# A change to a kernel

A Trainium2 kernel in raw Bass. Each change is traced through the code before it is run; then its result is given, and at the end why.

## The inputs

The reference program's inputs, by name, type and shape:

~~~text
L0_attn_a_x: float32 [16, 512, 256]
L0_attn_a_Wq: float32 [256, 256]
L0_attn_a_bq: float32 [256]
L0_attn_a_Wk: float32 [256, 256]
L0_attn_a_bk: float32 [256]
L0_attn_a_Wv: float32 [256, 256]
L0_attn_a_bv: float32 [256]
L0_attn_a_phase_bias: float32 [256]
L0_attn_b_hormone_vectors: float32 [2, 64]
L0_attn_b_norm_w: float32 [256]
L0_attn_b_in_proj_w: float32 [256, 1024]
L0_attn_b_conv_w: float32 [512, 4]
L0_attn_b_conv_b: float32 [512]
L0_attn_b_x_proj_w: float32 [512, 96]
L0_attn_b_dt_proj_w: float32 [64, 512]
L0_attn_b_dt_proj_b: float32 [512]
L0_attn_b_A_log: float32 [512, 16]
L0_attn_b_D: float32 [512]
L0_attn_b_out_proj_w: float32 [512, 256]
L0_ffn_expert_weights: float32 [2048, 2]
L0_ffn_expert_indices: int32 [2048, 2]
L0_ffn_w1_A: float32 [512, 256]
L0_ffn_w1_B: float32 [512, 1024]
L0_ffn_w2_A: float32 [512, 1024]
L0_ffn_w2_B: float32 [512, 256]
~~~

## The kernel

This version passes the check below. Parts that the changes do not touch are left out, as marked.

~~~python
import concourse.bass as bass
from concourse import mybir
from contextlib import ExitStack
import math
import numpy as np
F32 = mybir.dt.float32
I32 = mybir.dt.int32
F32R = mybir.dt.float32r
ALU = mybir.AluOpType
ACT = mybir.ActivationFunctionType
P = 128
EPS = 1e-5
# ... lines 13 to 25 left out
def run_steps(eng, emit, items, ahead, after=0):
# ... lines 27 to 34 left out
def attention(nc, x, wqkT, wvT, bqk, bv, phase, inv_wl, ident, x1):
    NB, S, D = x.shape
    TT, KT = S // P, D // P
    NF = 2 * KT
# ... lines 39 to 42 left out
    with ExitStack() as ctx:
        def sb(name, shape, dt=F32):
            return ctx.enter_context(nc.sbuf_tensor("a_" + name, shape, dt))
        def sem(name):
            return ctx.enter_context(nc.semaphore("a_" + name))
        w_qk = sb("w_qk", [P, KT, 2 * D])
        w_v = sb("w_v", [P, KT, D])
        b_v = sb("b_v", [P, D])
        id_sb = sb("ident", [P, P])
# ... lines 52 to 59 left out
        xT = [sb(f"xT{h}", [P, KT, S]) for h in range(2)]
# ... lines 61 to 66 left out
        theta = sb("theta", [P, NF, S])
        turns = sb("turns", [P, NF, S])
        rest = sb("rest", [P, NF, S])
        sin_in = sb("sin_in", [P, NF, S])
        cos_in = sb("cos_in", [P, NF, S])
        sin_f = [sb(f"sin_f{h}", [P, NF, S]) for h in range(2)]
        cos_f = [sb(f"cos_f{h}", [P, NF, S]) for h in range(2)]
        vals = [sb(f"vals{h}", [P, TT, D + 1]) for h in range(2)]
        probs = [sb(f"probs{h}", [P, TT, S]) for h in range(2)]
# ... lines 76 to 105 left out
        def _(sp):
            sp.dma_start(id_sb[:, :], ident).then_inc(w_loaded, 16)
            sp.dma_start(w_qk[:, :, :], wqkT.rearrange("(k p) e -> p k e", p=P)).then_inc(w_loaded, 16)
            sp.dma_start(w_v[:, :, :], wvT.rearrange("(k p) e -> p k e", p=P)).then_inc(w_loaded, 16)
            sp.dma_start(b_v[:, :], bv.to_broadcast([P, D])).then_inc(w_loaded, 16)
# ... lines 111 to 142 left out
        def _(dve):
# ... lines 144 to 147 left out
            nc.vector.tensor_tensor(shift[:, :], bqk_c[:, :], wl_c[:, :], ALU.mult).then_inc(shift_set, 1)
            dve.wait_ge(shift_set, 4)
            nc.vector.tensor_tensor(shift[:, :], shift[:, :], ph_c[:, :], ALU.add).then_inc(shift_set, 1)
            def emit(st):
                if st.has(2):
# ... lines 153 to 156 left out
                    for k in range(KT):
                        dve.wait_ge(xT_full, KT * b + k + 1)
                        nc.vector.tensor_copy(xT[h][:, k, :], ps_t[k][:, :]).then_inc(xT_copied, 1)
                if st.has(1):
# ... lines 161 to 163 left out
                    for v in range(2):
                        dve.wait_ge(ring_full[v], 3 * b + 3)
                        nc.vector.tensor_tensor(vals[h][:, 2 * v:2 * v + 2, 0:D],
                                                ring[v][:, :].rearrange("p (t d) -> p t d", d=D),
                                                b_v[:, :].unsqueeze(1).to_broadcast([P, 2, D]),
                                                ALU.add).then_inc(ring_free[v], 1)
                    for r in range(2):
                        dve.wait_ge(ring_free[r], 3 * b + 2)
                    nc.vector.tensor_scalar(turns[:, :, :], theta[:, :, :], 1.0 / (2.0 * math.pi), MAGIC,
                                            ALU.mult, ALU.add).then_inc(reduced, 1)
# ... lines 174 to 177 left out
                    nc.vector.scalar_tensor_tensor(out=rest[:, :, :], in0=turns[:, :, :], scalar=-C1,
                                                   in1=theta[:, :, :], op0=ALU.mult,
                                                   op1=ALU.add).then_inc(reduced, 1)
                    dve.wait_ge(reduced, 5 * b + 3)
                    nc.vector.scalar_tensor_tensor(out=rest[:, :, :], in0=turns[:, :, :], scalar=-C2,
                                                   in1=rest[:, :, :], op0=ALU.mult,
                                                   op1=ALU.add).then_inc(reduced, 1)
# ... lines 185 to 188 left out
                if st.has(3):
# ... lines 190 to 198 left out
                    nc.vector.tensor_scalar(var_eps[h][:, :], mv[h][:, :, 1], EPS, None,
                                            ALU.add).then_inc(var_done, 1)
                if st.has(0):
# ... lines 202 to 205 left out
                    for t in range(TT):
# ... lines 207 to 210 left out
                        ins = nc.vector.scalar_tensor_tensor(out=xout[h][:, t, :], in0=ps_o[r][:, 0:D],
                                                             scalar=rden[:, t:t + 1], in1=xres[h][:, t, :],
                                                             op0=ALU.mult, op1=ALU.add)
                        ins.then_inc(out_free[r], 1)
                if st.has(3):
                    h, n, b = st.half(3), st.turn(3), st.item(3)
                    dve.wait_ge(rstd_done, b + 1)
                    if st.reuses(3):
                        dve.wait_ge(xT_full, KT * (b - 1))
                    for t in range(TT):
                        ins = nc.vector.tensor_scalar(xn[h][:, t, :], xin[h][:, t, :], mv[h][:, t, 0:1],
                                                      rstd[h][:, t:t + 1], ALU.subtract, ALU.mult)
# ... lines 223 to 225 left out
        def _(act):
            act.wait_ge(shift_set, 5)
            def emit(st):
                if st.has(1):
                    b = st.item(1)
                    act.wait_ge(reduced, 5 * b)
                    for f in range(NF):
                        r = f % 2
                        act.wait_ge(ring_full[r], 3 * b + f // 2 + 1)
                        nc.scalar.activation(theta[:, f, :], ring[r][:, :], ACT.Identity,
                                             bias=shift[:, f:f + 1], scale=wl_c[:, f:f + 1])\
                            .then_inc(ring_free[r], 1)
                if st.has(0):
# ... lines 239 to 241 left out
                    for t in range(TT):
                        act.wait_ge(sim_full, TT * b + t + 1)
                        nc.scalar.activation(probs[h][:, t, :], ps_s[t % 2][:, :], ACT.Exp,
                                             scale=1.0 / math.sqrt(D)).then_inc(probs_ready, 1)
                if st.has(1):
# ... lines 247 to 253 left out
                    nc.scalar.activation(cos_f[h][:, :, :], cos_in[:, :, :], ACT.Sin, bias=half_pi[:, 0:1],
                                         scale=-1.0).then_inc(trig_in_used, 1)
            run_steps(act, emit, NB, 3)
        @block.tensor
        def _(pe):
            pe.wait_ge(w_loaded, 7 * 16)
            def take(st, use):
                r = use % 2
                pe.wait_ge(ring_free[r], 3 * st.item(1) + use // 2)
                return r
            def emit(st):
                if st.has(2):
                    h, b = st.half(2), st.item(2)
                    pe.wait_ge(xn_ready, TT * (b + 1))
                    for k in range(KT):
                        if st.has(1):
                            pe.wait_ge(xT_copied, KT * (b - 1) + k + 1)
                        for t in range(TT):
                            ins = nc.tensor.transpose(ps_t[k][:, t * P:(t + 1) * P],
                                                      xn[h][:, t, k * P:(k + 1) * P], id_sb[:, :])
                        ins.then_inc(xT_full, 1)
                if st.has(1):
                    h, b = st.half(1), st.item(1)
                    pe.wait_ge(xT_copied, KT * (b + 1))
                    for f in range(NF):
                        r = take(st, f)
                        for k in range(KT):
                            ins = nc.tensor.matmul(ring[r][:, :], w_qk[:, k, f * P:(f + 1) * P], xT[h][:, k, :],
                                                   start=(k == 0), stop=(k == KT - 1))
                        ins.then_inc(ring_full[r], 1)
                    for v in range(2):
                        r = take(st, NF + v)
                        for u in range(2):
                            t = 2 * v + u
                            for k in range(KT):
                                ins = nc.tensor.matmul(ring[r][:, u * D:(u + 1) * D],
                                                       xT[h][:, k, t * P:(t + 1) * P], w_v[:, k, :],
                                                       start=(k == 0), stop=(k == KT - 1))
                        ins.then_inc(ring_full[r], 1)
                if st.has(0):
                    h, n, b = st.half(0), st.turn(0), st.item(0)
                    pe.wait_ge(trig_in_used, 3 * b + 3)
                    for t in range(TT):
                        if t >= 2:
                            pe.wait_ge(probs_ready, TT * b + t - 1)
                        for m, feats in enumerate((cos_f[h], sin_f[h])):
                            for k in range(KT):
                                ins = nc.tensor.matmul(ps_s[t % 2][:, :], feats[:, KT + k, t * P:(t + 1) * P],
                                                       feats[:, k, :], start=(m == 0 and k == 0),
                                                       stop=(m == 1 and k == KT - 1))
# ... lines 304 to 315 left out
def expert_ffn(nc, tag, x, weights, indices, experts, w1aT, w1b, w2aT, w2b, ident):
    D = x.shape[2]
    TOK, TOPK = weights.shape
    ER, FF = w1b.shape
    E = experts.shape[1]
    R = ER // E
    GRP = 512
    NG, TT, KT = TOK // GRP, GRP // P, D // P
# ... lines 324 to 328 left out
    with ExitStack() as ctx:
        def sb(name, shape, dt=F32, stage=None):
            return (stage or ctx).enter_context(nc.sbuf_tensor(tag + name, shape, dt))
        def sem(name):
            return ctx.enter_context(nc.semaphore(tag + name))
        x_all = sb("x_all", [P, NT, D])
        xT_all = sb("xT_all", [P, KT, TOK])
        gate_all = sb("gate_all", [P, PAIRS, TOK])
        w_1a = sb("w_1a", [P, KT, E, 2, R])
# ... lines 338 to 344 left out
        T_BANK = [ps_up[0][:, k, :] for k in range(KT)]
# ... lines 346 to 373 left out
        with ExitStack() as one:
            id_sb = sb("ident", [P, P], stage=one)
# ... lines 376 to 391 left out
            def _(sp):
# ... lines 393 to 399 left out
                sp.dma_start(id_sb[:, :], ident).then_inc(w_loaded, 16)
# ... lines 401 to 407 left out
                for half in range(2):
                    for k in range(KT):
# ... lines 410 to 421 left out
            def _(dve):
# ... lines 423 to 431 left out
                nc.vector.tensor_scalar(var_eps[:, :], mv[:, :, 1], EPS, None, ALU.add).then_inc(var_done, 1)
# ... lines 433 to 435 left out
                for k in range(TOPK):
                    nc.vector.tensor_tensor(hit[k][:, :, :], ex_sb[:, :].unsqueeze(1).to_broadcast([P, NT, E]),
                                            g_f[:, :, k:k + 1].to_broadcast([P, NT, E]),
                                            ALU.is_equal).then_inc(gate_steps, 1)
                dve.wait_ge(gate_steps, 1 + TOPK)
                for k in range(TOPK):
                    nc.vector.tensor_tensor(hit[k][:, :, :], hit[k][:, :, :],
                                            g_w[:, :, k:k + 1].to_broadcast([P, NT, E]),
                                            ALU.mult).then_inc(gate_steps, 1)
                dve.wait_ge(gate_steps, 1 + 2 * TOPK)
                nc.vector.tensor_tensor(gate[:, :, :], hit[0][:, :, :], hit[1][:, :, :],
                                        ALU.add).then_inc(gate_steps, 1)
                dve.wait_ge(gate_steps, 2 + 2 * TOPK)
                dve.wait_ge(rstd_done, 1)
                for g in range(NG):
                    if g:
                        dve.wait_ge(xT_full, g)
                    for t in range(TT):
                        n = g * TT + t
                        ins = nc.vector.tensor_scalar(xn[:, t, :], x_all[:, n, :], mv[:, n, 0:1],
                                                      rstd[:, n:n + 1], ALU.subtract, ALU.mult)
# ... lines 457 to 459 left out
                    nc.vector.tensor_copy(gate_x[:, :, :, :], gate[:, g * TT:(g + 1) * TT, :].unsqueeze(3)
                                          .to_broadcast([P, TT, E, R])).then_inc(gate_x_ready, 1)
                    dve.wait_ge(w_high, g + 1)
                    pair = slice(2 * g, 2 * g + 2)
                    nc.vector.tensor_tensor(w_lo[:, pair, :], raw[g % 2][:, :, :], w_hi[:, pair, :].bitcast(F32),
                                            ALU.subtract).then_inc(w_low, 1)
            @block.scalar
            def _(act):
                for g in range(NG):
                    act.wait_ge(raw_loaded[g % 2], 32 * (g // 2 + 1))
                    nc.scalar.activation(w_hi[:, 2 * g:2 * g + 2, :], raw[g % 2][:, :, :], ACT.Copy)\
                        .then_inc(w_high, 1)
                    act.wait_ge(xT_full, g + 1)
                    for k in range(KT):
                        nc.scalar.activation(xT_all[:, k, g * GRP:(g + 1) * GRP], T_BANK[k],
                                             ACT.Copy).then_inc(xT_ready, 1)
                    for p in range(PAIRS):
                        act.wait_ge(gate_full, PAIRS * g + p + 1)
                        nc.scalar.activation(gate_all[:, p, g * GRP:(g + 1) * GRP], G_BANK[p],
                                             ACT.Copy).then_inc(gate_copied, 1)
            @block.tensor
            def _(pe):
                pe.wait_ge(w_loaded, 4 * 16)
                for g in range(NG):
                    pe.wait_ge(xn_ready, g + 1)
                    if g:
                        pe.wait_ge(xT_ready, KT * g)
                    for k in range(KT):
                        for t in range(TT):
                            ins = nc.tensor.transpose(T_BANK[k][:, t * P:(t + 1) * P],
                                                      xn[:, t, k * P:(k + 1) * P], id_sb[:, :])
                    ins.then_inc(xT_full, 1)
                    pe.wait_ge(gate_x_ready, g + 1)
                    for p in range(PAIRS):
                        if g:
                            pe.wait_ge(gate_copied, PAIRS * (g - 1) + p + 1)
                        for t in range(TT):
                            ins = nc.tensor.matmul(G_BANK[p][:, t * P:(t + 1) * P],
                                                   gate_x[:, t, 2 * p:2 * p + 2, :].rearrange("p e r -> p (e r)"),
                                                   id_sb[:, :], start=True, stop=True)
                        ins.then_inc(gate_full, 1)
        with ExitStack() as two:
# ... lines 502 to 515 left out
            def _(dve):
                dve.sem_inc(gelu_done, UB)
                dve.sem_inc(down_done, UB)
                dve.sem_inc(c_ready, 1)
                dve.sem_inc(y_ready, 2)
                dve.sem_inc(a_ready, 1)
                dve.sem_inc(stored, 16)
# ... lines 523 to 527 left out
                with dve.Fori(0, NG) as g:
                    low(g, 0)
                    low(g, 1)
                    for p in range(PAIRS):
# ... lines 532 to 537 left out
                        nc.vector.tensor_tensor(c_sb[:, p, :], ps_c[:, :], gate_all[:, p, bass.ds(g * GRP, GRP)],
                                                ALU.mult).then_inc(c_ready, 1)
                    dve.wait_ge(stored, 16 * g + 16)
                    for t in range(TT):
                        dve.wait_ge(y_full, TT * g + t + 1 + TT)
                        nc.vector.tensor_tensor(x_new[:, t, :], Y_BANK[t % 2],
                                                x_all[:, bass.ds(g * TT + t, 1), :].rearrange("p a d -> p (a d)"),
                                                ALU.add).then_inc(y_ready, 1)
            @block.scalar
            def _(act):
                def high(g, n):
                    act.wait_ge(a_full, E * g + n + 1)
                    act.wait_ge(up_done, UPS * g + FT * (n // 2 - 1) + UPS)
                    nc.scalar.activation(a_split[n // 2 % 2][:, n % 2, :], ps_y[:, :], ACT.Copy)\
# ... lines 552 to 563 left out
            def _(pe):
                pe.sem_inc(up_done, UPS)
                pe.sem_inc(y_full, TT)
                pe.wait_ge(w2_loaded, 6 * 16)
                def ranks(g, n):
# ... lines 569 to 571 left out
                    for k in range(KT):
                        ins = nc.tensor.matmul(ps_y[:, :], w_1a[:, k, n, :, :].rearrange("p h r -> p (h r)"),
                                               xT_all[:, k, bass.ds(g * GRP, GRP)],
                                               start=(k == 0), stop=(k == KT - 1))
# ... lines 576 to 607 left out
                        down(g, k)
                        if k // FT < PAIRS - 1 and k % FT in (0, 3):
                            ranks(g, 2 * (k // FT) + 2 + k % FT // 3)
                    pe.wait_ge(c_ready, PAIRS * (g + 1) + 1)
                    for t in range(TT):
                        pe.wait_ge(y_ready, TT * g + t + 1)
                        for p in range(PAIRS):
                            ins = nc.tensor.matmul(Y_BANK[t % 2], c_sb[:, p, t * P:(t + 1) * P],
                                                   w_2b[:, p, :], start=(p == 0), stop=(p == PAIRS - 1))
                        ins.then_inc(y_full, 1)
def mamba(nc, x_in, out, w_in, conv_w, conv_b, norm_w, w_x, w_dt, b_dt, a_log, d_skip, w_out,
          pick_bc, sum_n, ident):
    NB, S, D = x_in.shape
    DI = w_out.shape[0]
    K = conv_w.shape[2]
    R = w_dt.shape[0]
    RX = w_x.shape[1]
    N = (RX - R) // 2
    TT, KT, CT = S // P, D // P, DI // P
    CH = 32
    Q = P // CH
    G = N // Q
    BLK = DI // CH
    BPT = BLK // CT
# ... lines 632 to 638 stand in the diff
    F_ALL = F_BC + 2 * G
    F_PER = [len(range(r, F_ALL, FB)) for r in range(FB)]
    with ExitStack() as ctx:
        def sb(name, shape, dt=F32):
            return ctx.enter_context(nc.sbuf_tensor("m_" + name, shape, dt))
        def sem(name):
            return ctx.enter_context(nc.semaphore("m_" + name))
        def bank(name):
            return ctx.enter_context(nc.psum_tensor("m_" + name, [P, 512], F32))
        win = sb("win", [P, KT, 2 * DI])
        wx = sb("wx", [P, CT, RX])
        wdt = sb("wdt", [RX, DI])
# ... lines 651 to 656 stand in the diff
        nega = sb("nega", [P, BLK, G])
        pick_s = sb("pick_s", [RX, 2 * G, P])
        sum_q = sb("sum_q", [P, CH])
        id_sb = sb("ident", [P, P])
        neg_half = sb("neg_half", [P, TT])
        xin = sb("xin", [P, TT, D])
        xl = sb("xl", [P, TT, D])
        x_new = sb("x_new", [P, TT, D])
        stats = sb("stats", [P, TT, 6])
        mv = sb("mv", [P, TT, 2])
        var_eps = sb("var_eps", [P, TT])
        rstd = sb("rstd", [P, TT])
        ms_eps = sb("ms_eps", [P, TT])
        rrms = sb("rrms", [P, TT])
        hT = sb("hT", [P, KT, S])
        fr1 = sb("fr1", [P, 2, PAD + S])
        fr2 = sb("fr2", [P, 2, S])
# ... lines 674 to 680 stand in the diff
        dt_rep = [sb(f"dt_rep{r}", [P, S]) for r in range(2)]
        du_rep = [sb(f"du_rep{r}", [P, S]) for r in range(2)]
        decay = [sb(f"decay{r}", [P, G, S]) for r in range(2)]
        state = [sb(f"state{r}", [P, G, S]) for r in range(RING)]
        ps_y = [bank(f"ps_y{r}") for r in range(2)]
        ps_o = [bank(f"ps_o{r}") for r in range(2)]
        ps_f = [bank(f"ps_f{r}") for r in range(FB)]
        w_loaded = sem("w_loaded")
        a_ready = sem("a_ready")
        scaled = sem("scaled")
        half_set = sem("half_set")
        xin_loaded = sem("xin_loaded")
        mv_done = sem("mv_done")
        var_done = sem("var_done")
        rstd_done = sem("rstd_done")
        ms_done = sem("ms_done")
        rrms_done = sem("rrms_done")
        xl_ready = sem("xl_ready")
        res_ready = sem("res_ready")
        res_stored = sem("res_stored")
        xh_ready = sem("xh_ready")
# ... lines 702 to 709 stand in the diff
        z_ready = sem("z_ready")
        xd_ready = sem("xd_ready")
        sp_in = sem("sp_in")
        sp_exp = sem("sp_exp")
        sp_ln = sem("sp_ln")
        sp_w = sem("sp_w")
        sp_steps = sem("sp_steps")
        du_ready = sem("du_ready")
        dt_ready = sem("dt_ready")
        bc_ready = sem("bc_ready")
        dt_spread = [sem(f"dt_spread{r}") for r in range(2)]
        du_spread = [sem(f"du_spread{r}") for r in range(2)]
        decay_ready = sem("decay_ready")
        drive_ready = sem("drive_ready")
        scanned = sem("scanned")
        weighed = sem("weighed")
        summed = sem("summed")
        y_read = sem("y_read")
        y_skip = sem("y_skip")
        gated = sem("gated")
        o_full = sem("o_full")
        o_read = sem("o_read")
        res_back = sem("res_back")
        stored = sem("stored")
# ... lines 734 to 739 stand in the diff
            return len(range(use % FB, F_BC, FB)) * b + use // FB + 1
        def spread(b, q):
            return 16 * (BLK // 2 * b + q // 2 + 1)
        block = ctx.enter_context(nc.Block())
        @block.sync
        def _(sp):
            for dst, src in ((id_sb[:, :], ident), (win[:, :, :], w_in.rearrange("(k p) e -> p k e", p=P)),
                             (wx[:, :, :], w_x.rearrange("(k p) e -> p k e", p=P)),
                             (wdt[0:R, :], w_dt), (wout[:, :, :], w_out.rearrange("(k p) e -> p k e", p=P)),
                             (cw[:, :, :], conv_w), (cb[:, :], conv_b), (nw[:, :], norm_w), (bdt[:, :], b_dt),
                             (dsk[:, :], d_skip), (nega[:, :, :], a_log), (pick_s[:, :, :], pick_bc), (sum_q[:, :], sum_n)):
                sp.dma_start(dst, src).then_inc(w_loaded, 16)
            def spread_block(st, o, q):
                h, b = st.half(o), st.item(o)
                c, r = BLK * b + q, q % 2
                rows_q = slice(CH * (q % BPT), CH * (q % BPT) + CH)
                again = q >= 2 or st.has(o - 1)
                if q % (BLK // 2) == 0:
                    sp.wait_ge(dt_ready, 2 * b + q // (BLK // 2) + 1)
                if again:
                    sp.wait_ge(decay_ready, G * (c - 1))
                sp.dma_start(dt_rep[r][:, :], dt_sb[h][rows_q, q // BPT, :].unsqueeze(1).to_broadcast([CH, Q, S]))\
                    .then_inc(dt_spread[r], 16)
                if q % (BLK // 2) == 0:
# ... lines 764 to 770 stand in the diff
                    spread_block(st, 0, 0)
                    spread_block(st, 0, 1)
                for q in range(BLK):
                    if q < BLK - 2 and st.has(0):
                        spread_block(st, 0, q + 2)
                    if q >= BLK - 2 and st.has(1) and st.has(0):
                        spread_block(st, 1, q + 2 - BLK)
                    if q == 0 and st.has(1):
                        sp.wait_ge(res_ready, st.item(1) + 1)
                        sp.dma_start(rows(out, st.item(1)), xin[:, :, :]).then_inc(res_stored, 16)
                    if q == 1 and st.has(-1):
                        b = st.item(-1)
                        sp.wait_ge(res_stored, 16 * (b + 1))
                        if st.has(-2):
                            sp.wait_ge(stored, 16 * b)
                        sp.dma_start(x_new[:, :, :], rows(out, b)).then_inc(res_back, 16)
                    if q == 2 and st.has(2):
                        if st.has(1):
                            sp.wait_ge(res_stored, 16 * st.item(2))
                        sp.dma_start(xin[:, :, :], rows(x_in, st.item(2))).then_inc(xin_loaded, 16)
                    if q == 9 and st.has(-1):
                        sp.wait_ge(o_read, 2 * (st.item(-1) + 1))
                        sp.dma_start(rows(out, st.item(-1)), x_new[:, :, :]).then_inc(stored, 16)
            run_steps(sp, emit, NB, 2, 1)
            sp.wait_ge(stored, 16 * NB)
        @block.gpsimd
        def _(pool):
            nc.gpsimd.memset(neg_half[:, :], -0.5).then_inc(half_set, 1)
            pool.wait_ge(half_set, 1)
            def emit(st):
                for q in range(BLK):
                    if st.has(0):
                        h, b = st.half(0), st.item(0)
                        c = BLK * b + q
                        pool.wait_ge(scanned, c + 1)
                        if q == 0:
                            pool.wait_ge(bc_ready, 2 * G * (b + 1))
                        s = state[q % RING]
                        nc.gpsimd.tensor_tensor(s[:, :, :], s[:, :, :], bc_sb[h][:, G:2 * G, :],
                                                ALU.mult).then_inc(weighed, 1)
                    if st.has(1) and 11 <= q < 13:
# ... lines 812 to 818 stand in the diff
                        pool.wait_ge(y_read, CT * st.item(0) + c + 1)
                        nc.gpsimd.tensor_tensor(u_sb[h][:, c, :], u_sb[h][:, c, :], z_sb[h][:, c, :],
                                                ALU.mult).then_inc(gated, 1)
                    if st.has(2) and q == 14:
                        pool.wait_ge(xl_ready, st.item(2) + 1)
                        nc.gpsimd.tensor_tensor(xin[:, :, :], xin[:, :, :], xl[:, :, :],
                                                ALU.add).then_inc(res_ready, 1)
                    if st.has(2) and q == 12:
                        pool.wait_ge(var_done, st.item(2) + 1)
                        nc.gpsimd.tensor_tensor(rstd[:, :], var_eps[:, :], neg_half[:, :],
                                                ALU.pow).then_inc(rstd_done, 1)
                    if st.has(2) and q == 13:
                        pool.wait_ge(ms_done, 3 * (st.item(2) + 1))
                        nc.gpsimd.tensor_tensor(rrms[:, :], ms_eps[:, :], neg_half[:, :],
                                                ALU.pow).then_inc(rrms_done, 1)
            run_steps(pool, emit, NB, 2, 1)
        @block.vector
        def _(dve):
            dve.wait_ge(w_loaded, 16 * 13)
            nc.vector.memset(wdt[R:RX, :], 0.0).then_inc(scaled, 1)
            nc.vector.memset(fr1[:, :, 0:PAD], 0.0).then_inc(scaled, 1)
            for r in range(2):
                nc.vector.memset(decay[r][:, :, 0:1], 0.0).then_inc(scaled, 1)
            nc.vector.tensor_scalar(cw[:, :, :], cw[:, :, :], 0.5, None, ALU.mult).then_inc(scaled, 1)
# ... lines 843 to 862 stand in the diff
                    if c == 0 and st.reuses(1):
                        dve.wait_ge(o_full, 2 * (b - 1))
                    dve.wait_ge(u_tanh, CT * b + c + 1)
                    nc.vector.scalar_tensor_tensor(out=u_sb[h][:, c, :], in0=fr3[:, r, :], scalar=1.0,
                                                   in1=fr2[:, r, :], op0=ALU.add,
                                                   op1=ALU.mult).then_inc(u_ready, 1)
                if 8 <= q < 10:
                    for c in (2 * (q - 8), 2 * (q - 8) + 1):
                        use = F_Z + c
                        dve.wait_ge(z_tanh, CT * b + c + 1)
                        nc.vector.scalar_tensor_tensor(out=z_sb[h][:, c, :], in0=z_sb[h][:, c, :], scalar=1.0,
                                                       in1=ps_f[use % FB][:, :], op0=ALU.add,
                                                       op1=ALU.mult).then_inc(f_free[use % FB], 1)
                if 11 <= q < 13:
                    i = q - 11
                    n = 2 * b + i
                    w = fr1[:, :, PAD:PAD + S]
                    dve.wait_ge(sp_w, n + 1)
                    nc.vector.scalar_tensor_tensor(out=w, in0=w, scalar=1.0, in1=fr2[:, :, :],
                                                   op0=ALU.subtract, op1=ALU.subtract).then_inc(sp_steps, 1)
                    dve.wait_ge(sp_steps, 2 * n + 1)
                    dve.wait_ge(sp_ln, n + 1)
                    nc.vector.tensor_tensor(w, fr3[:, :, :], w, ALU.subtract).then_inc(sp_steps, 1)
                    dve.wait_ge(sp_steps, 2 * n + 2)
                    nc.vector.scalar_tensor_tensor(out=dt_sb[h][:, 2 * i:2 * i + 2, :], in0=hT[:, :, :], scalar=0.0,
                                                   in1=w, op0=ALU.max, op1=ALU.add).then_inc(dt_ready, 1)
            def norm(st, q):
                b = st.item(2)
                if q == 11:
# ... lines 892 to 899 left out
                    nc.vector.tensor_scalar(var_eps[:, :], mv[:, :, 1], EPS, None, ALU.add).then_inc(var_done, 1)
                if q == 13:
                    dve.wait_ge(rstd_done, b + 1)
                    nc.vector.tensor_tensor(ms_eps[:, :], rstd[:, :], rstd[:, :], ALU.mult).then_inc(ms_done, 1)
                    dve.wait_ge(ms_done, 3 * b + 1)
                    nc.vector.tensor_tensor(ms_eps[:, :], ms_eps[:, :], mv[:, :, 1], ALU.mult).then_inc(ms_done, 1)
                    dve.wait_ge(ms_done, 3 * b + 2)
                    nc.vector.tensor_scalar(ms_eps[:, :], ms_eps[:, :], EPS, None, ALU.add).then_inc(ms_done, 1)
                    if st.has(1):
                        dve.wait_ge(f_full[1], f_count(b - 1, F_T + 1))
                    for t in range(TT):
                        ins = nc.vector.tensor_scalar(xl[:, t, :], xin[:, t, :], mv[:, t, 0:1], rstd[:, t:t + 1],
                                                      ALU.subtract, ALU.mult)
                    ins.then_inc(xl_ready, 1)
            def read_y(st, o, c):
                h, b = st.half(o), st.item(o)
                n = CT * b + c
                dve.wait_ge(summed, BLK // 2 * b + BPT // 2 * (c + 1))
                nc.vector.scalar_tensor_tensor(out=u_sb[h][:, c, :], in0=u_sb[h][:, c, :], scalar=dsk[:, c:c + 1],
                                               in1=ps_y[c % 2][:, :], op0=ALU.mult, op1=ALU.add).then_inc(y_read, 1)
# ... lines 920 to 922 left out
                nc.vector.tensor_tensor(u_sb[h][:, c, :], u_sb[h][:, c, :], z_sb[h][:, c, :],
                                        ALU.mult).then_inc(gated, 1)
            def emit(st):
                for q in range(BLK):
                    if st.has(0):
# ... lines 928 to 935 left out
                        nc.vector.tensor_tensor(s[:, :, :], du_rep[q % 2][:, :].unsqueeze(1).to_broadcast([P, G, S]),
                                                bc_sb[h][:, 0:G, :], ALU.mult).then_inc(drive_ready, 1)
                        dve.wait_ge(drive_ready, c + 1)
                        dve.wait_ge(decay_ready, G * (c + 1))
                        flat = s[:, :, :].rearrange("p g t -> p (g t)")
                        nc.vector.tensor_tensor_scan(flat, decay[q % 2][:, :, :].rearrange("p g t -> p (g t)"),
                                                     flat, 0.0, ALU.mult, ALU.add).then_inc(scanned, 1)
                    if q in (7, 11, 15) and st.has(0):
                        read_y(st, 0, (q - 7) // 4)
                    if q == 3 and st.has(-1):
                        read_y(st, -1, CT - 1)
                    if st.has(-1) and q in (4, 5):
                        b = st.item(-1)
                        v = q - 4
                        dve.wait_ge(res_back, 16 * (b + 1))
                        dve.wait_ge(o_full, 2 * b + v + 1)
                        nc.vector.tensor_tensor(x_new[:, 2 * v:2 * v + 2, :], x_new[:, 2 * v:2 * v + 2, :],
                                                ps_o[v][:, :].rearrange("p (t d) -> p t d", d=D),
                                                ALU.add).then_inc(o_read, 1)
                    if st.has(1):
                        front(st, q)
                    if st.has(2):
                        norm(st, q)
            run_steps(dve, emit, NB, 2, 1)
        @block.scalar
# ... lines 961 to 967 stand in the diff
                    for k in range(KT):
                        use = F_T + k
                        act.wait_ge(f_full[use % FB], f_count(b, use))
                        if k == 0 and st.has(0):
# ... lines 972 to 994 stand in the diff
                        act.wait_ge(f_full[use % FB], f_count(b, use))
                        if c == 0 and st.reuses(1):
                            act.wait_ge(gated, CT * (b - 1))
                        nc.scalar.activation(z_sb[h][:, c, :], ps_f[use % FB][:, :], ACT.Tanh).then_inc(z_tanh, 1)
                if q == 9:
                    use = F_X
                    act.wait_ge(f_full[use % FB], f_count(b, use))
                    if st.has(0):
                        act.wait_ge(bc_ready, 2 * G * b)
                    nc.scalar.activation(xd[:, :], ps_f[use % FB][0:RX, :], ACT.Copy).then_inc(f_free[use % FB], 1)
                if 10 <= q < 12:
                    i = q - 10
                    n = 2 * b + i
                    for k in range(2):
                        c = 2 * i + k
                        use = F_DT + c
                        act.wait_ge(f_full[use % FB], f_count(b, use))
                        if i:
                            act.wait_ge(dt_ready, 2 * b + 1)
                        nc.scalar.activation(hT[:, k, :], ps_f[use % FB][:, :], ACT.Identity,
                                             bias=bdt[:, c:c + 1]).then_inc(f_free[use % FB], 1)
                    for k in range(2):
                        use = F_DT + 2 * i + k
                        act.wait_ge(f_free[use % FB], f_read(b, use))
                    nc.scalar.activation(fr2[:, :, :], hT[:, :, :], ACT.Abs).then_inc(sp_in, 1)
                    act.wait_ge(sp_in, n + 1)
                    nc.scalar.activation(fr2[:, :, :], fr2[:, :, :], ACT.Exp, scale=-1.0).then_inc(sp_exp, 1)
                    act.wait_ge(sp_exp, n + 1)
                    nc.scalar.activation(fr1[:, :, PAD:PAD + S], fr2[:, :, :], ACT.Identity,
                                         bias=1.0).then_inc(sp_w, 1)
                    nc.scalar.activation(fr3[:, :, :], fr2[:, :, :], ACT.Ln, bias=1.0).then_inc(sp_ln, 1)
                if 12 <= q < 16:
                    for k in range(2):
                        g = 2 * (q - 12) + k
                        use = F_BC + g
                        act.wait_ge(f_full[use % FB], f_count(b, use))
                        nc.scalar.activation(bc_sb[h][:, g, :], ps_f[use % FB][:, :], ACT.Copy).then_inc(bc_ready, 1)
            def decays(st, o, q):
                c = BLK * st.item(o) + q
                act.wait_ge(dt_spread[q % 2], spread(st.item(o), q))
                if q >= 2 or st.has(o - 1):
                    act.wait_ge(scanned, c - 1)
                for g in range(G):
                    nc.scalar.activation(decay[q % 2][:, g, 1:S], dt_rep[q % 2][:, 1:S], ACT.Exp,
                                         scale=nega[:, q, g:g + 1]).then_inc(decay_ready, 1)
            def emit(st):
                if st.has(0) and not st.has(-1):
                    decays(st, 0, 0)
                for q in range(BLK):
                    if q < BLK - 1 and st.has(0):
                        decays(st, 0, q + 1)
                    if q == BLK - 1 and st.has(1) and st.has(0):
                        decays(st, 1, 0)
                    if st.has(1):
                        front(st, q)
                    if st.has(2) and q == 15:
                        b = st.item(2)
                        act.wait_ge(rrms_done, b + 1)
                        act.wait_ge(res_ready, b + 1)
                        for t in range(TT):
                            nc.scalar.activation(xl[:, t, :], xl[:, t, :], ACT.Copy,
                                                 scale=rrms[:, t:t + 1]).then_inc(xh_ready, 1)
            run_steps(act, emit, NB, 2, 1)
# ... lines 1058 to 1064 stand in the diff
                    if use - FB >= F_BC:
                        pe.wait_ge(bc_ready, 2 * G * b + use - FB - F_BC + 1)
                    else:
                        pe.wait_ge(f_free[use % FB], f_read(b, use - FB))
# ... lines 1069 to 1074 stand in the diff
                    pe.wait_ge(xh_ready, TT * (b + 1))
                    for k in range(KT):
                        f = take(st, F_T + k)
                        for t in range(TT):
# ... lines 1079 to 1095 stand in the diff
                    for c in range(CT):
                        ins = nc.tensor.matmul(f[0:RX, :], wx[:, c, :], u_sb[h][:, c, :],
                                               start=(c == 0), stop=(c == CT - 1))
                    ins.then_inc(f_full[F_X % FB], 1)
                if 10 <= q < 12:
                    for c in (2 * (q - 10), 2 * (q - 10) + 1):
                        use = F_DT + c
                        f = take(st, use)
                        pe.wait_ge(f_free[F_X % FB], f_read(b, F_X))
                        nc.tensor.matmul(f[:, :], wdt[:, c * P:(c + 1) * P], xd[:, :], start=True,
                                         stop=True).then_inc(f_full[use % FB], 1)
                if 12 <= q < 16:
                    for k in range(2):
                        g = 2 * (q - 12) + k
                        use = F_BC + g
                        f = take(st, use)
                        nc.tensor.matmul(f[:, :], pick_s[:, g, :], xd[:, :], start=True,
                                         stop=True).then_inc(f_full[use % FB], 1)
            def sum_pair(st, o, q):
                b = st.item(o)
                tile = q // BPT
                if q % BPT == 0:
                    if tile >= 2:
                        pe.wait_ge(y_read, CT * b + tile - 1)
                    elif st.has(o - 1):
                        pe.wait_ge(y_read, CT * b + tile - 1)
                pe.wait_ge(weighed, BLK * b + q + 2)
                for g in range(G):
                    for k in range(2):
                        p0 = CH * ((q + k) % BPT)
                        ins = nc.tensor.matmul(ps_y[tile % 2][p0:p0 + CH, :], sum_q[:, :],
# ... lines 1127 to 1129 left out
            def project(st, v):
# ... lines 1131 to 1134 left out
                for u in range(2):
                    t = 2 * v + u
                    for c in range(CT):
                        ins = nc.tensor.matmul(ps_o[v][:, u * D:(u + 1) * D], u_sb[h][:, c, t * P:(t + 1) * P],
# ... lines 1139 to 1155 left out
def kernel(**inputs):
# ... lines 1157 to 1159 left out
    NB, S, D = x.shape
# ... lines 1161 to 1165 left out
    DI, N = m["A_log"].shape
    R, CH, E = m["dt_proj_w"].shape[0], 32, 8
    Q = P // CH
    G = N // Q
    part = np.arange(P)
    state_row = R + Q * np.arange(2 * G)[:, None] + (part % Q)[None, :]
    pick_bc = np.arange(R + 2 * N)[:, None, None] == state_row[None, :, :]
    sum_n = (part // Q)[:, None] == np.arange(CH)[None, :]
    lay = {
# ... lines 1175 to 1196 left out
        "a_log": m["A_log"].reshape(DI // CH, CH, G, Q).transpose(1, 3, 0, 2).reshape(P, DI // CH, G),
# ... lines 1198 to 1218 left out
~~~

## The check

Each version is built for the chip and then run in the instruction-level simulator with its race detector on. The run must end, and the outputs must be finite and agree with the reference within bounds. A version can fail by a data race, a semaphore race, a deadlock, NaN or inf, wrong values, a read of memory that it has not written, or a refusal by the build. The simulator fills memory that was never written with NaN and refuses most reads of bytes that still belong to an earlier tile. The race detector takes semaphore waits and drains, with what follows from them, as order. Queue order serves between TensorE's matmuls and transposes, except in the row-tile case below; on another engine it does not order a compute instruction's write after an earlier compute instruction's read, whatever the distance. It also counts as data races, when nothing orders them, two engines on one PSUM bank and 32-partition quadrant, reads included; two matmuls from different row tiles of one tiling mode into one bank and quadrant; and two Pool instructions in which different Q7 cores both read or both write the same 16 partitions, the cores being counted from each operand's start partition. A wait on an engine's compute instruction covers its earlier compute instructions. Most reads of SBUF or PSUM bytes last written under another tensor's name are refused, padding included.

## Change 1, to the kernel above

~~~diff
--- before.py
+++ after.py
@@ -632,7 +632,10 @@
     PAD = K - 1
     RING = 4
     FB = 4
-    F_T, F_U, F_Z = 0, KT, KT + CT
+    F_T = 0
+    F_U = [KT] + [KT + 2 * c - 1 for c in range(1, CT)]
+    F_V = [u + 1 for u in F_U[1:]] + [KT + 2 * CT - 1]
+    F_Z = KT + 2 * CT
     F_X = F_Z + CT
     F_DT = F_X + 1
     F_BC = F_DT + CT
@@ -651,6 +654,7 @@
         wout = sb("wout", [P, CT, D])
         cw = sb("cw", [P, CT, K])
         cb = sb("cb", [P, CT])
+        tap = sb("tap", [P, CT, K, P])
         nw = sb("nw", [P, KT])
         bdt = sb("bdt", [P, CT])
         dsk = sb("dsk", [P, CT])
@@ -674,7 +678,7 @@
         fr3 = sb("fr3", [P, 2, S])
         xd = sb("xd", [RX, S])
         dt_sb = [sb(f"dt{h}", [P, CT, S]) for h in range(2)]
-        du_sb = [sb(f"du{h}", [P, CT, S]) for h in range(2)]
+        du_sb = [sb(f"du{r}", [P, CT // 2, S]) for r in range(3)]
         u_sb = [sb(f"u{h}", [P, CT, S]) for h in range(2)]
         z_sb = [sb(f"z{h}", [P, CT, S]) for h in range(2)]
         bc_sb = [sb(f"bc{h}", [P, 2 * G, S]) for h in range(2)]
@@ -702,8 +706,6 @@
         f_full = [sem(f"f_full{r}") for r in range(FB)]
         f_free = [sem(f"f_free{r}") for r in range(FB)]
         hT_ready = sem("hT_ready")
-        taps = sem("taps")
-        conv_done = sem("conv_done")
         u_tanh = sem("u_tanh")
         u_ready = sem("u_ready")
         z_tanh = sem("z_tanh")
@@ -734,6 +736,8 @@
         NW = 15
         def rows(t, b):
             return t[bass.ds(b, 1), :, :].rearrange("a (t p) d -> p (a t) d", p=P)
+        def du_pair(h, i):
+            return du_sb[1 + h if i else 0]
         def f_count(b, use):
             return F_PER[use % FB] * b + use // FB + 1
         def f_read(b, use):
@@ -764,7 +768,8 @@
                     sp.wait_ge(du_ready, 2 * b + q // (BLK // 2) + 1)
                 if again:
                     sp.wait_ge(drive_ready, c - 1)
-                sp.dma_start(du_rep[r][:, :], du_sb[h][rows_q, q // BPT, :].unsqueeze(1).to_broadcast([CH, Q, S]))\
+                sp.dma_start(du_rep[r][:, :],
+                             du_pair(h, q // BPT // 2)[rows_q, q // BPT % 2, :].unsqueeze(1).to_broadcast([CH, Q, S]))\
                     .then_inc(du_spread[r], 16)
             def emit(st):
                 if st.has(0) and not st.has(-1):
@@ -812,7 +817,7 @@
                         h, b, i = st.half(1), st.item(1), q - 11
                         pair = slice(2 * i, 2 * i + 2)
                         pool.wait_ge(dt_ready, 2 * b + i + 1)
-                        nc.gpsimd.tensor_tensor(du_sb[h][:, pair, :], dt_sb[h][:, pair, :], u_sb[h][:, pair, :],
+                        nc.gpsimd.tensor_tensor(du_pair(h, i)[:, :, :], dt_sb[h][:, pair, :], u_sb[h][:, pair, :],
                                                 ALU.mult).then_inc(du_ready, 1)
                     if st.has(0) and q in (7, 11, 15):
                         h, c = st.half(0), (q - 7) // 4
@@ -843,20 +848,15 @@
             nc.vector.tensor_scalar(cb[:, :], cb[:, :], 0.5, None, ALU.mult).then_inc(scaled, 1)
             nc.vector.tensor_scalar(win[:, :, DI:2 * DI], win[:, :, DI:2 * DI], 0.5, None,
                                     ALU.mult).then_inc(scaled, 1)
+            dve.wait_ge(scaled, 5)
+            for c in range(CT):
+                for k in range(K):
+                    nc.vector.tensor_scalar(tap[:, c, k, :], id_sb[:, :], cw[:, c, k:k + 1], None,
+                                            ALU.mult).then_inc(scaled, 1)
             dve.wait_ge(a_ready, 1)
             nc.vector.tensor_scalar(nega[:, :, :], nega[:, :, :], -1.0, None, ALU.mult).then_inc(scaled, 1)
             def front(st, q):
                 h, b = st.half(1), st.item(1)
-                if 4 <= q < 4 + CT:
-                    c = q - 4
-                    r = c % 2
-                    dve.wait_ge(taps, 2 * (CT * b + c + 1))
-                    for k in range(PAD):
-                        if k:
-                            dve.wait_ge(conv_done, PAD * (CT * b + c) + k)
-                        nc.vector.scalar_tensor_tensor(out=fr2[:, r, :], in0=fr1[:, r, k:k + S],
-                                                       scalar=cw[:, c, k:k + 1], in1=fr2[:, r, :],
-                                                       op0=ALU.mult, op1=ALU.add).then_inc(conv_done, 1)
                 if 5 <= q < 5 + CT:
                     c = q - 5
                     r = c % 2
@@ -961,7 +961,7 @@
         def _(act):
             act.wait_ge(w_loaded, 16 * 13)
             nc.scalar.activation(nega[:, :, :], nega[:, :, :], ACT.Exp).then_inc(a_ready, 1)
-            act.wait_ge(scaled, 8)
+            act.wait_ge(scaled, 8 + CT * K)
             def front(st, q):
                 h, b = st.half(1), st.item(1)
                 if q == 1:
@@ -972,23 +972,23 @@
                             act.wait_ge(dt_ready, 2 * b)
                         nc.scalar.activation(hT[:, k, :], ps_f[use % FB][:, :], ACT.Copy,
                                              scale=nw[:, k:k + 1]).then_inc(f_free[use % FB], 1)
-                if 5 <= q < 5 + CT:
-                    c = q - 5
-                    r = c % 2
-                    act.wait_ge(conv_done, PAD * (CT * b + c + 1))
-                    nc.scalar.activation(fr3[:, r, :], fr2[:, r, :], ACT.Tanh).then_inc(u_tanh, 1)
                 if 3 <= q < 3 + CT:
                     c = q - 3
+                    use = F_U[c]
+                    act.wait_ge(f_full[use % FB], f_count(b, use))
+                    nc.scalar.activation(fr1[:, c % 2, PAD:PAD + S], ps_f[use % FB][:, :],
+                                         ACT.Copy).then_inc(f_free[use % FB], 1)
+                if 4 <= q < 4 + CT:
+                    c = q - 4
                     r = c % 2
-                    use = F_U + c
+                    use = F_V[c]
                     act.wait_ge(f_full[use % FB], f_count(b, use))
                     if c >= 2:
                         act.wait_ge(u_ready, CT * b + c - 1)
-                    nc.scalar.activation(fr2[:, r, :], ps_f[use % FB][:, :], ACT.Identity, bias=cb[:, c:c + 1],
-                                         scale=cw[:, c, PAD:K]).then_inc(taps, 1)
-                    nc.scalar.activation(fr1[:, r, PAD:PAD + S], ps_f[use % FB][:, :], ACT.Copy).then_inc(taps, 1)
-                    act.wait_ge(taps, 2 * (CT * b + c + 1))
-                    act.sem_inc(f_free[use % FB], 1)
+                    nc.scalar.activation(fr2[:, r, :], ps_f[use % FB][:, :], ACT.Identity,
+                                         bias=cb[:, c:c + 1]).then_inc(f_free[use % FB], 1)
+                    act.wait_ge(f_free[use % FB], f_read(b, use))
+                    nc.scalar.activation(fr3[:, r, :], fr2[:, r, :], ACT.Tanh).then_inc(u_tanh, 1)
                 if 7 <= q < 9:
                     for c in (2 * (q - 7), 2 * (q - 7) + 1):
                         use = F_Z + c
@@ -1058,7 +1058,7 @@
         @block.tensor
         def _(pe):
             pe.wait_ge(w_loaded, 16 * 13)
-            pe.wait_ge(scaled, 8)
+            pe.wait_ge(scaled, 8 + CT * K)
             def take(st, use):
                 b = st.item(1)
                 if use >= FB:
@@ -1069,6 +1069,12 @@
                 elif st.has(0):
                     pe.wait_ge(bc_ready, 2 * G * b)
                 return ps_f[use % FB]
+            def project_in(st, use, e):
+                f = take(st, use)
+                for k in range(KT):
+                    ins = nc.tensor.matmul(f[:, :], win[:, k, e * P:(e + 1) * P], hT[:, k, :],
+                                           start=(k == 0), stop=(k == KT - 1))
+                ins.then_inc(f_full[use % FB], 1)
             def front(st, q):
                 h, b = st.half(1), st.item(1)
                 if q == 1:
@@ -1079,17 +1085,23 @@
                             ins = nc.tensor.transpose(f[:, t * P:(t + 1) * P], xl[:, t, k * P:(k + 1) * P],
                                                       id_sb[:, :])
                         ins.then_inc(f_full[k % FB], 1)
-                if 3 <= q < 3 + CT or 7 <= q < 9:
-                    if q == 3:
-                        for k in range(KT):
-                            pe.wait_ge(f_free[k], f_read(b, F_T + k))
-                    for e in (q - 3,) if q < 7 else (CT + 2 * (q - 7), CT + 2 * (q - 7) + 1):
-                        use = F_U + e
-                        f = take(st, use)
-                        for k in range(KT):
-                            ins = nc.tensor.matmul(f[:, :], win[:, k, e * P:(e + 1) * P], hT[:, k, :],
-                                                   start=(k == 0), stop=(k == KT - 1))
-                        ins.then_inc(f_full[use % FB], 1)
+                if q == 3:
+                    for k in range(KT):
+                        pe.wait_ge(f_free[k], f_read(b, F_T + k))
+                if 3 <= q < 3 + CT:
+                    project_in(st, F_U[q - 3], q - 3)
+                if 4 <= q < 4 + CT:
+                    c = q - 4
+                    use = F_V[c]
+                    f = take(st, use)
+                    pe.wait_ge(f_free[F_U[c] % FB], f_read(b, F_U[c]))
+                    for k in range(K):
+                        ins = nc.tensor.matmul(f[:, :], tap[:, c, k, :], fr1[:, c % 2, k:k + S],
+                                               start=(k == 0), stop=(k == K - 1))
+                    ins.then_inc(f_full[use % FB], 1)
+                if 7 <= q < 9:
+                    for c in (2 * (q - 7), 2 * (q - 7) + 1):
+                        project_in(st, F_Z + c, CT + c)
                 if q == 9:
                     f = take(st, F_X)
                     pe.wait_ge(u_ready, CT * (b + 1))
~~~

### Trace

1. The hunks in order.
- Use numbers: `F_U`, `F_V` become lists and `F_Z` moves to `KT + 2 * CT`. This renumbers banks `ps_f[use % FB]`, `f_full` and `f_free`.
- `tap` [P, CT, K, P] is added.
- `du_sb` goes from two [P, CT, S] tensors to three [P, CT // 2, S].
- Semaphores `taps` and `conv_done` go; `du_pair(h, i)` is added.
- The SP spread of `du` and the Pool product use `du_pair`.
- DVE builds `tap` and loses its convolution on `fr1`/`fr2`.
- ACT and PE wait for `scaled` at `8 + CT * K`.
- ACT copies `F_U` to `fr1`, then reads `F_V` into `fr2` and takes Tanh into `fr3`.
- PE gains `project_in` and a convolution by matmul with `tap`.

2. Use numbers. The loops over q imply KT=2, CT=4, 2G=8 and BLK=16; `fr1[:, r, k:k+S]` with `w_qk`-style shapes gives S=512, D=256, and PAD=3, K=4. So `F_U` = [2,3,5,7] and `F_V` = [4,6,8] + [9]. Then z is 10..13, X 14, DT 15..18, BC 19..26, and F_ALL is 27. No number is skipped or doubled. PE issues q=3: 2; q=4: 3,4; q=5: 5,6; q=6: 7,8; q=7: 9,10,11; q=8: 12,13. The order is ascending, so `f_count` = `F_PER * b + use // FB + 1` counts correctly in each bank.

3. Does every use below 19 give one `f_free`? T, U, V, X and DT get one from ACT each, and z one from DVE. Bank 2 holds 2,6,10,14,18: five, equal to `len(range(2, 19, 4))`. Bank 3 holds 3,7,11,15: four. The old `act.sem_inc` is replaced by `.then_inc(f_free...)` on both new activations. The counts agree.

4. Can different engines' increments meet one `f_free` wait? Bank 1: T(1), 5, 9 by ACT, 13 by DVE, 17 by ACT. Use 13 is issued only after `take` waits for use 9's free, and DVE can increment only after 13 is full and tanh is taken. PE's extra wait `f_free[F_U[c] % FB]` comes before the next use of that bank: at `F_V[1]`=6 it asks bank 3 for use 3 while 7 is not yet issued; at `F_V[3]`=9 it asks for 7 while 11 is not issued. Increments within a bank are serialized by `take`.

5. Setup. DVE increments `scaled`: wdt 1, fr1 2, decay 3 and 4, `cw` 5. `dve.wait_ge(scaled, 5)` therefore covers halving `cw` before it becomes a pointer scalar; the Trainium skill on VectorE warns that its DRAIN does not make a same-engine read-after-write safe, and a semaphore wait is present. cb is 6, win 7, the taps 16 more, nega last: 24 = 8 + 16. ACT supplies `a_ready` before waiting for 24, so there is no cycle. `id_sb` is covered by DVE's `w_loaded` wait.

6. Is the convolution the same function? `tap[:, c, k, :]` is a diagonal matrix holding the halved tap, so `lhsT.T @ rhs` multiplies each channel by it. Windows run k=0..3 over width 515: 3..514 for the last, in bounds. Columns 0..2 are the DVE zeros, and PE waits for 24. Bias is the halved `cb`. Hence `fr2` is half of conv plus bias, as before, and u = (tanh + 1) * fr2 is unchanged. Operands are SBUF fp32 at 128 partitions, and the output is 512 fp32, one bank, with start on k=0 only. They are legal and all full row tiles.

7. `fr1` hazards. ACT writes slot c%2. For c=2 (q=5), has PE finished reading slot 0 for c=0? ACT at q=4 waited for `f_full` of `F_V[0]`, whose increment is on the last tap matmul. For c=3, the q=5 wait for `F_V[1]` serves. PE's read after the write waits `f_free[F_U[c]]`. Softplus at q=10 writes both slots; ACT has passed `F_V[2]` and `F_V[3]` at q=6 and q=7. For the next item at q=3, the printed `act.wait_ge(dt_ready, 2 * b)` at q=1 covers DVE's last use of w. All close.

8. `fr2`/`fr3` hazards. Tanh reads `fr2` after `act.wait_ge(f_free[use % FB], f_read(b, use))`, which covers the write. For c=2, `u_ready` at CT*b+1 says DVE read slot 0, and DVE had waited `u_tanh`, so ACT's own Tanh read is also over. For c=0,1, the previous softplus reads of `fr2` and `fr3` precede `dt_ready`, including Ln, since DVE waited `sp_ln`. Before Abs at q=10 the path is u_ready, X, xd, DT full. DVE at u waits `u_tanh`, which covers the earlier `fr2` write on ACT. Removing the DVE convolution removes no other wait needed here.

9. Could the tighter ACT/PE ping-pong lock up? PE `F_V[0]` at q=4 needs ACT's q=3 copy; ACT q=4 needs PE's 3 then 4, in that order on both sides. PE q=5 use 5 needs T's free; use 6 needs uses 2 and 3 freed, ACT q=3 and q=4. PE q=6 use 8 needs 4 and 5, ACT q=4 and q=5. PE q=7 use 9 needs 7, ACT q=6; 10 needs 6; 11 needs 7. PE q=8 use 12 needs 8 (q=6) and 13 needs 9 (ACT q=7, read first there). ACT q=6 needs u of c=0 from DVE q=5, which needs Tanh from ACT q=4. DVE q=8 needs `z_tanh` from ACT q=7. Every edge goes back or follows queue order. ACT's `decays` at step q waits only for scan q-1, which DVE runs before its front of that step. The placement of `sum_pair` is in left-out lines, but ACT at step q asks PE for no later step than before.

10. `du_pair`. `1 + h if i else 0` parses as `(1 + h) if i else 0`, so the first pair is shared by all items. Is `du_sb[0]` overwritten while item b-1 is still spread? Blocks 0..7 have `q // 4 // 2` = 0 and read it. Pool writes item b's first pair at q=11, after `pool.wait_ge(scanned, c + 1)` for block 11 of item b-1 earlier in the same pass. That scan follows DVE's drives of blocks 0..7, which consume `du_rep`; DVE's `du_spread` wait is in left-out lines, not altered. The DMA reads are then complete. For i=1 at q=12, `du_sb[1 + h]` was last used by item b-2. SP reads after `du_ready` 2b+1 at block 0 and 2b+2 at block 8. Indices `q // BPT % 2` match the pair slices.

11. Space. `tap` adds 8192 bytes and `du_sb` falls from 16384 to 12288: net +4096. Sum with RX=96, in bytes: win 8192, wx 1536, wdt 2048, wout 4096, tap 8192, pick 4096, nega 256, id and sum_q 640; xin, xl, x_new 12288; hT 4096, fr1 4120, fr2 and fr3 8192, xd 2048; dt 16384, du 12288, u 16384, z 16384, bc 32768; dt_rep and du_rep 8192, decay 16384, state 32768; small tensors 328. The total is 211680. The Trainium skill on SBUF gives about 208 KiB usable. About 1,150 bytes remain; padding small tensors to 32 bytes costs under 200. It fits, narrowly. PSUM stays at 2+2+4 banks.

12. Weighing. No fault was found. The riskiest new access is Pool's overwrite of the single `du_sb[0]`, closed by `pool.wait_ge(scanned, c + 1)`; next is the `fr1` slot reuse, closed by the ACT wait on `F_V`. The residual doubts are the narrow SBUF margin and the left-out DVE spread wait. The forecast is a pass.

Verdict before the run: it passes the check (chance of passing: 88 in 100).

### Result

The version passed the check.

## Why change 1 passed

A near version failed with a data race:

~~~text
PsumBankConflict: PSUM bank conflict (core 0): Activation READ(m_ps_f1) and the earlier PE WRITE(m_ps_f1) both use PSUM bank 5, partitions 0-31, and nothing orders them: the earlier instruction is PE instruction #1906 and engine Activation is only synchronized with PE instructions through #1904.
Prior Instruction I-6771 :  PE Matmult out=[dt.float32@m_ps_f1_set:[[512, 128], [1, 512]]] in=[dt.float32@m_hT_set+512:[[1024, 128], [1, 512]], dt.float32@m_win_set+1280:[[2048, 128], [1, 128]]] start_tensor_calc=False stop_tensor_calc=True tile_size=(128, 128) tile_position=(0, 0)  update:S[m_f_full1]++1
[cut]
~~~

From that version to this one:

~~~diff
--- before.py
+++ after.py
@@ -635,5 +635,5 @@
     F_T = 0
     F_U = [KT] + [KT + 2 * c - 1 for c in range(1, CT)]
-    F_V = [u + 2 for u in F_U[1:]] + [KT + 2 * CT - 1]
+    F_V = [u + 1 for u in F_U[1:]] + [KT + 2 * CT - 1]
     F_Z = KT + 2 * CT
     F_X = F_Z + CT
~~~

The easiest place to break was the use numbering. Every bank, count and wait comes from a use number, so each number must name one fill of `ps_f[use % FB]`. `F_V = [u + 1 for u in F_U[1:]] + [KT + 2 * CT - 1]` gives 4, 6, 8, 9 beside `F_U` = 2, 3, 5, 7: all distinct, and ascending in PE order.

The near version's `u + 2` gives 5, 7, 9, 9. Use 5 is then both the first convolution output and the projection for c=2. PE fills `ps_f[1]` with four tap matmuls at q=4, and at q=5 `project_in` fills it again. Its `take` asks only for use 1's free, already counted, so nothing makes it wait for the first fill's reader.

The message fits: `m_win_set+1280` is k=1, e=2, so #1906 is the second matmul of that projection, and #1904 is likely the last tap matmul. ACT's wait for `f_count(b, 5)` is met by the first fill. Whether the Activation READ is the `fr2` bias pass or the `fr1` copy is cut off.

The deciding rule, from the check and the Trainium skill's PSUM page, is that two engines on one bank and 32-partition quadrant need an order between them. The page gives such a collision as a hardware error; no chip run was made.

The trace in hindsight. The forecast was right. Step 2 decided it, by listing the uses and finding "No number is skipped or doubled"; steps 3 and 4 added that each use is freed once and serialized by `take`. Step 9 is false where it says that ACT's `decays` "waits only for scan q-1": it also has `act.wait_ge(dt_spread[q % 2], spread(st.item(o), q))`. That DMA wait is unchanged and closed no cycle here. The 211680 bytes of step 11 recount correctly, and the pass settles the space doubt. Step 9 rested on the left-out placement of `sum_pair`, and step 10 on DVE's left-out `du_spread` wait; the simulator found no fault in either.

To carry over. When a change renumbers uses that index shared PSUM banks and semaphore counts, write out all the lists and check that every number occurs once and that the producer issues them in ascending order.
